# A change to a kernel

A Trainium2 kernel in raw Bass. Each change is traced through the code before it is run; then its result is given, and at the end why.

## The inputs

From the reference program:

~~~python
kernel_name = 'mk_adaln_ffn_d2_seqx_r4_0c89f5'
~~~

The reference program's inputs, by name, type and shape:

~~~text
x: float32 [4, 512, 512]
fside_BxSxS_0: float32 [4, 512, 512]
cond_512: float32 [4, 128]
L0_cond_w: float32 [512]
L0_cond_u: float32 [512]
L0_ffn_gate_w: float32 [8, 512]
L0_ffn_router_bias: float32 [8]
L0_ffn_W1: float32 [8, 512, 352]
L0_ffn_W3: float32 [8, 512, 352]
L0_ffn_W2: float32 [8, 352, 512]
L0_ffn_sw1: float32 [704, 512]
L0_ffn_sw3: float32 [704, 512]
L0_ffn_sw2: float32 [512, 704]
L1_cond_w: float32 [512]
L1_cond_u: float32 [512]
L1_ffn_gate_w: float32 [14, 512]
L1_ffn_cls_w: float32 [14, 512]
L1_ffn_extra_scale: float32 [14]
L1_ffn_extra_bias: float32 [14]
L1_ffn_wg: float32 [14, 352, 512]
L1_ffn_wu: float32 [14, 352, 512]
L1_ffn_wd: float32 [14, 512, 352]
L1_ffn_sg: float32 [704, 512]
L1_ffn_su: float32 [704, 512]
L1_ffn_sd: float32 [512, 704]
~~~

## The kernel

This version passes the check below. Parts that the changes do not touch are left out, as marked.

~~~python
from contextlib import ExitStack
import numpy as np
import concourse.bass as bass
from concourse import mybir
P = 128
B, T, D = 4, 512, 512
N = B * T
NT = N // P
C = D // P
F = 352
FC = -(-F // P)
EXPERTS = (8, 14)
K = 2
SLOTS = tuple(N * K // P + e for e in EXPERTS)
UP = C * 2 * F
WC = UP + FC * D
PIECES = ((0, UP // 2), (UP // 2, UP), (UP, WC))
NP, UPP = len(PIECES), 2
UP_PIECES, DOWN_PIECES = range(UPP), range(UPP, NP)
EM, SM = max(EXPERTS), max(SLOTS)
LAYERS = len(EXPERTS)
NW = LAYERS * B * C
AHEAD_X = 4
SLOT_UNITS = (NT * 2 + EXPERTS[0] - 4) // 4
SLOT_ROUNDS = SLOT_UNITS // 2
LATE = (3, 2, 2)
assert NW // 2 + SLOT_UNITS + sum(LATE) == NW and SLOT_UNITS % 2
E30 = float(np.float32(np.exp(np.float32(30.0))))
def build(nc, x, kt, cond, wdec, ub, gates, bias, scale1, wts, out):
    f32, i32, f32r = mybir.dt.float32, mybir.dt.int32, mybir.dt.float32r
    ALU, ACT, AX = mybir.AluOpType, mybir.ActivationFunctionType, mybir.AxisListType
    ds = bass.ds
    ctx = ExitStack()
    with ctx:
        def sb(name, shape, dt=f32):
            return ctx.enter_context(nc.sbuf_tensor(name, shape, dt))
        def ps(name):
            return ctx.enter_context(nc.psum_tensor(name, [P, 512], f32))
        def sem(name):
            return ctx.enter_context(nc.semaphore(name))
        base_d = nc.dram_tensor("base_d", [N + P, D], f32, kind="Internal").ap()
        x1_d = nc.dram_tensor("x1_d", [N + P, D], f32, kind="Internal").ap()
        acc_d = (x1_d, out)
        xacc = sb("xacc", [P, NT, D])
        ratio = sb("ratio", [P, B, C, T])
        raw = sb("raw", [P, WC])
        w_hi = sb("w_hi", [P, 2 * WC], f32r)
        w_lo = sb("w_lo", [P, 2 * WC], f32r)
        ident = sb("ident", [P, P])
        before = sb("before", [P, P])
        ones = sb("ones", [P, P])
        bTs = sb("bTs", [P, 4 * D])
        bT = [bTs[:, i * D:(i + 1) * D] for i in range(4)]
        xs = bT
        xTh = [sb(f"xTh{i}", [P, C * P], f32r) for i in range(2)]
        xTl = [sb(f"xTl{i}", [P, C * P], f32r) for i in range(2)]
        g = [sb(f"g{i}", [P, FC * P]) for i in range(2)]
        gTh = sb("gTh", [P, FC * P], f32r)
        gTl = sb("gTl", [P, FC * P], f32r)
        yb = [sb(f"yb{i}", [P, D]) for i in range(2)]
        btok = yb
        kb = [sb(f"kb{i}", [P, T]) for i in range(2)]
        ek = [sb(f"ek{i}", [P, T]) for i in range(2)]
        euk = [sb(f"euk{i}", [P, T]) for i in range(2)]
        ekv, eukv = sb("ekv", [P, T]), sb("eukv", [P, T])
        fwd = sb("fwd", [P, T])
        bwd = sb("bwd", [P, T + 1])
        rec = sb("rec", [P, T])
        condb = ekv[:, :].rearrange("p (b n) -> p b n", b=B)
        wl = sb("wl", [P, LAYERS, C])
        ul = sb("ul", [P, NW])
        dec = sb("dec", [P, LAYERS, B, C])
        osc = sb("osc", [P, LAYERS, B, C])
        tf = sb("tf", [P, B])
        dfac, sfac = sb("dfac", [P, B]), sb("sfac", [P, B])
        gw = [sb("gw0", [P, C, EXPERTS[0]]), sb("gw1", [P, C, 2 * EXPERTS[1]])]
        biasb = [sb(f"biasb{l}", [P, EXPERTS[l]]) for l in range(LAYERS)]
        scaleb = sb("scaleb", [P, EXPERTS[1]])
        iota_e = sb("iota_e", [P, EM])
        rows_j = sb("rows_j", [P, NT])
        iota_s = sb("iota_s", [P, SM])
        seg = sb("seg", [P, EM, NT])
        rA, rB, rC, rD = sb("rA", [P, D]), fwd, rec, bTs
        zrow = rA
        oh = [ekv, eukv]
        both = bwd
        m16 = [sb(f"m16{i}", [P, NT]) for i in range(3)]
        cnt = [sb(f"cnt{i}", [P, EM]) for i in range(4)]
        wsel2 = sb("wsel2", [P, K * NT])
        wsel = [wsel2[:, j * NT:(j + 1) * NT] for j in range(K)]
        pos2 = sb("pos2", [P, K * NT])
        pos_i = sb("pos_i", [P, K * NT], i32)
        row_q, slot_s = sb("row_q", [P, K * NT]), sb("slot_s", [P, K * NT])
        iota_q = sb("iota_q", [P, P])
        token1 = sb("token1", [P, K, NT])
        spare1 = sb("spare1", [P, 1])
        flat_ratio = ratio[:, :, :, :].rearrange("p b c t -> p (b c t)")
        in_row = flat_ratio[:, 0:K * NT * P].rearrange("p (k q) -> p k q", k=K * NT)
        def in_slot(l):
            n = SLOTS[l]
            return flat_ratio[:, K * NT * P:K * NT * (P + 2 * n)].rearrange("p (k a s) -> p k a s", k=K * NT, a=2)
        slot_w = sb("slot_w", [P, SM])
        slot_f = sb("slot_f", [P, 2, SM])
        slot_i = sb("slot_i", [P, SM], i32)
        CHANGED, ORD, UPCODE, DOWNCODE, OTHER, BUF = range(6)
        BUF1 = 1024
        tab = sb("tab", [P, 5, SM], i32)
        tabf = sb("tabf", [P, 6, SM])
        chosen = sb("chosen", [P, EM + 2], i32)
        h1 = [ps(f"h1_{i}") for i in range(2)]
        h3 = [ps(f"h3_{i}") for i in range(2)]
        XT, GT, Y, LG = ps("XT"), ps("GT"), ps("Y"), ps("LG")
        params_in = sem("params_in")
        wkv_p_in = sem("wkv_p_in")
        xacc_in = [sem(f"xacc_in{t}") for t in range(NT)]
        consts = sem("consts")
        spare_zero = sem("spare_zero")
        dw_in = [sem(f"dw_in{p}") for p in range(NP)]
        dw_hi, dw_lo = sem("dw_hi"), sem("dw_lo")
        ex_in = [[sem(f"ex_in{l}_{p}") for p in range(NP)] for l in range(LAYERS)]
        ex_hi = [sem(f"ex_hi{l}") for l in range(LAYERS)]
        ex_lo = [sem(f"ex_lo{l}") for l in range(LAYERS)]
        xs_in = [sem(f"xs_in{i}") for i in range(AHEAD_X)]
        y_out = sem("y_out")
        raw_landed = sem("raw_landed")
        acc_out = sem("acc_out")
        k_in = [sem(f"k_in{i}") for i in range(2)]
        base_out = [sem(f"base_out{i}") for i in range(2)]
        h1_ps, h3_ps = sem("h1_ps"), sem("h3_ps")
        silu_sb = sem("silu_sb")
        g_sb = sem("g_sb")
        gT_ps = sem("gT_ps")
# ... lines 133 to 151 left out
        U = [0, 2 * NT + SLOTS[0]]
        X = [0, 2 * NT + SLOTS[0]]
        V = [0, NT + SLOTS[0]]
        W = [0, 3 * NP]
        def static_buffer(m):
            return WC if m // NP % 3 == 1 else 0
        PARTS = {0: (("fin", 1),), 1: (("x", 0),), 2: (("fin", 2),), 3: (("x", 1),), 4: (("fin", 3),),
                 5: (("x", 2),), 7: (("fin", 4), ("x", 3))}
        LAST = {0: (("fin", 1), ("fin", 2), ("fin", 3))}
        AHEAD = 5
        def parts(b, k):
            table = LAST if b == B - 1 else PARTS
            before_k = sum(len(table.get(i, ())) for i in range(k))
            return [(kind, j, b * 8 + (AHEAD + before_k + n)) for n, (kind, j) in enumerate(table.get(k, ()))]
        block = ctx.enter_context(nc.Block())
        @block.sync
        def _(sp):
            def load_w(l, e, p, loaded):
                lo, hi = PIECES[p]
                sp.dma_start(raw[:, lo:hi], wts[l][ds(e, 1), :, lo:hi].rearrange("e p n -> (e p) n")).then_inc(loaded[p], 16)
            def load_x(l, t):
                sp.dma_start(xacc[:, t, :], (x, x1_d)[l][t * P:(t + 1) * P, :]).then_inc(xacc_in[t], 16)
            def store_base(l, t, q):
                sp.wait_ge(xT_sb, q + (2 * NT * l + 1))
                sp.dma_start(base_d[t * P:(t + 1) * P, :], btok[t % 2][:, :]).then_inc(base_out[t % 2], 16)
            def store_acc(l, t):
                sp.wait_ge(y_added, NT * l + t + 2)
                sp.dma_start(acc_d[l][t * P:(t + 1) * P, :], xacc[:, t, :]).then_inc(acc_out, 16)
            def load_ahead(l, s, pieces):
                changed = sp.value_load(tab[0:1, CHANGED, ds(s, 1)])
                with sp.If(changed > 0):
                    o = sp.value_load(tab[0:1, ORD, ds(s, 1)], min_val=0, max_val=EM - 1)
                    e = sp.value_load(chosen[0:1, ds(o + 2, 1)], min_val=0, max_val=EXPERTS[l] - 1)
                    for p in pieces:
                        sp.wait_ge(ex_lo[l], o * NP + (p + 2))
                        load_w(l, e, p, ex_in[l])
            for l in range(LAYERS):
                E, NS = EXPERTS[l], SLOTS[l]
                if l == 0:
                    sp.dma_start(condb, cond.rearrange("p (b n) -> p b n", b=B)).then_inc(wkv_p_in, 16)
                    sp.dma_start(wl[:, :, :], wdec.rearrange("p (l c) -> p l c", l=LAYERS)).then_inc(wkv_p_in, 16)
                    sp.dma_start(ul[:, :], ub).then_inc(wkv_p_in, 16)
                    for p in range(NP):
                        load_w(l, E, p, dw_in)
                    for t in range(4):
                        load_x(l, t)
                    for i in range(2):
                        sp.dma_start(gw[i][:, :, :], gates[i].rearrange("p (c e) -> p c e", c=C)).then_inc(params_in, 16)
                        sp.dma_start(biasb[i][:, :], bias[i]).then_inc(params_in, 16)
                    sp.dma_start(scaleb[:, :], scale1).then_inc(params_in, 16)
                else:
                    o = sp.value_load(tab[0:1, ORD, SLOTS[0] - 1:SLOTS[0]], min_val=0, max_val=EM - 1)
                    for p in range(NP):
                        sp.wait_ge(ex_in[0][p], o * 16 + 32)
                        load_w(l, E, p, dw_in)
                    sp.wait_ge(acc_out, 16 * NT)
                    sp.wait_ge(y_out, 16 * SLOTS[0])
                    for t in range(4):
                        load_x(l, t)
                for p in range(NP):
                    sp.wait_ge(dw_lo, W[l] + p + 1)
                    load_w(l, E + 1, p, dw_in)
                for t in range(4, NT):
                    load_x(l, t)
                if l == 0:
                    sp.wait_ge(consts, 1)
                    for d in (base_d, *acc_d):
                        sp.dma_start(d[N:N + P, :], zrow[:, :]).then_inc(spare_zero, 16)
                store_base(l, 0, 4)
                for b in range(B):
                    for k in range(8):
                        for kind, j, q in parts(b, k):
                            if kind == "fin":
                                store_base(l, b * 4 + j, q)
                        if k % 2:
                            store_acc(l, b * 4 + k // 2)
                        if b == B - 1 and k == 5:
                            sp.wait_ge(routed, l + 1)
                            first = sp.value_load(chosen[0:1, 0:1], min_val=0, max_val=E - 1)
                            for p in range(NP):
                                sp.wait_ge(dw_lo, W[l] + NP + p + 1)
                                load_w(l, first, p, dw_in)
                second = sp.value_load(chosen[0:1, 1:2], min_val=0, max_val=E - 1)
                for p in range(NP):
                    sp.wait_ge(dw_lo, W[l] + 2 * NP + p + 1)
                    load_w(l, second, p, ex_in[l])
                load_ahead(l, 0, UP_PIECES)
                with sp.Fori(0, NS - 1) as s:
                    load_ahead(l, s, DOWN_PIECES)
                    load_ahead(l, s + 1, UP_PIECES)
                load_ahead(l, NS - 1, DOWN_PIECES)
            sp.wait_ge(y_out, 16 * (SLOTS[0] + SLOTS[1]))
            sp.wait_ge(acc_out, 16 * NT * LAYERS)
            sp.wait_ge(spare_zero, 48)
        @block.gpsimd
        def _(pool):
            for n in range(2):
                pool.dma_start(kb[n][:, :], kt[n, :, :]).then_inc(k_in[n], 16)
            nc.gpsimd.memset(zrow[:, :], 0.0).then_inc(consts, 1)
            nc.gpsimd.memset(ones[:, :], 1.0).then_inc(consts, 1)
            nc.gpsimd.memset(ident[:, :], 0.0).then_inc(consts, 1)
            pool.wait_ge(consts, 3)
            nc.gpsimd.affine_select(out=ident[:, :], in_=ident[:, :], compare_op=ALU.not_equal, fill=1.0, base=0,
                                    pattern=[[-1, P]], channel_multiplier=1).then_inc(consts, 1)
            nc.gpsimd.affine_select(out=before[:, :], in_=ones[:, :], compare_op=ALU.is_gt, fill=0.0, base=0,
                                    pattern=[[1, P]], channel_multiplier=-1).then_inc(consts, 1)
            def iota(dst, pattern, base=0, by_row=0):
                nc.gpsimd.iota(dst, pattern, base=base, channel_multiplier=by_row,
                               allow_small_or_imprecise_dtypes=True).then_inc(consts, 1)
            iota(iota_e[:, :], [[1, EM]])
            iota(rows_j[:, :], [[P, NT]])
            iota(iota_s[:, :], [[1, SM]], 1)
            iota(seg[:, :, :], [[0, EM], [1, NT]])
            iota(iota_q[:, :], [[1, P]])
            iota(token1[:, :, :], [[0, K], [P, NT]], 1, 1)
            iota(spare1[:, :], [[1, 1]], N + 1, 1)
            def clamp(n, par):
                pool.wait_ge(exp_k, n + 1)
                pool.sem_inc(pool_on, 1)
                nc.gpsimd.tensor_scalar(ek[par][:, :], ek[par][:, :], E30, None, ALU.min).then_inc(min_k, 1)
                pool.wait_ge(exp_u, n + 1)
                pool.sem_inc(pool_on, 1)
                nc.gpsimd.tensor_scalar(euk[par][:, :], euk[par][:, :], E30, None, ALU.min).then_inc(min_u, 1)
            def products(n, par, load=True):
                pool.wait_ge(min_k, n + 1)
                if not (isinstance(n, int) and n == 0):
                    pool.wait_ge(wkv, n)
                nc.gpsimd.tensor_tensor(ekv[:, :], ek[par][:, :], kb[par][:, :], ALU.mult).then_inc(kv, 1)
                pool.wait_ge(min_u, n + 1)
                nc.gpsimd.tensor_tensor(eukv[:, :], euk[par][:, :], kb[par][:, :], ALU.mult).then_inc(ukv, 1)
                if load:
                    pool.wait_ge(ukv, n + 1)
                    pool.wait_ge(kv, n + 1)
                    pool.dma_start(kb[par][:, :], kt[ds(n + 2, 1), :, :].rearrange("n p t -> (n p) t")).then_inc(k_in[par], 16)
            def add_den(n, par):
                pool.wait_ge(min_u, n + 1)
                pool.wait_ge(den_sum, n + 1)
                nc.gpsimd.tensor_tensor(rec[:, :], rec[:, :], euk[par][:, :], ALU.add).then_inc(den, 1)
            def add_num(n):
                pool.wait_ge(num_sum, n + 1)
                pool.wait_ge(ukv, n + 1)
                nc.gpsimd.tensor_tensor(fwd[:, :], fwd[:, :], eukv[:, :], ALU.add).then_inc(num, 1)
            def gather(l, s):
                if s < AHEAD_X:
                    pool.wait_ge(slots_known, l + 1)
                    pool.wait_ge(x_lo, V[l] + NT)
                    pool.wait_ge(xT_ps, X[l] + 2 * NT)
                    for par in range(2):
                        pool.wait_ge(base_out[par], 16 * (NT // 2) * (l + 1))
                else:
                    pool.wait_ge(xT_ps, X[l] + 2 * NT + s - AHEAD_X + 1)
                if l == 0 and s == 0:
                    pool.wait_ge(spare_zero, 48)
                nc.gpsimd.indirect_dma_start(xs[s % AHEAD_X], None, base_d[:, :],
                                             bass.IndirectOffsetOnAxis(ap=slot_i[:, s:s + 1], axis=0)).then_inc(xs_in[s % AHEAD_X], 16)
            def add_rows(l, s):
                pool.wait_ge(y_copied, l * SLOTS[0] + s + 1)
                if s == 0:
                    pool.wait_ge(acc_out, 16 * NT * (l + 1))
                if l or s:
                    pool.wait_ge(y_out, 16 * (l * SLOTS[0] + s))
                nc.gpsimd.indirect_dma_start(acc_d[l][:, :], bass.IndirectOffsetOnAxis(ap=slot_i[:, s:s + 1], axis=0),
                                             yb[s % 2][:, :], None, compute_op=ALU.add).then_inc(y_out, 16)
# ... lines 315 to 320 left out
            for l in range(LAYERS):
                NS = SLOTS[l]
# ... lines 323 to 325 left out
                    if s + AHEAD_X < NS:
                        gather(l, s + AHEAD_X)
                    if s:
                        add_rows(l, s - 1)
                    n, k = NW // 2 + (s - 2) // 4, (s - 2) % 4
                    if l == 0 and 2 <= s < 2 + 4 * SLOT_UNITS:
                        if k == 0:
                            products(n, n % 2, load=n + 2 < NW)
                        elif k == 1:
                            add_den(n, n % 2)
                        elif k == 2:
                            add_num(n)
                            clamp(n + 1, (n + 1) % 2)
                add_rows(l, NS - 1)
                if l == 0:
                    for n in range(NW - sum(LATE), NW):
                        products(n, n % 2, load=n + 2 < NW)
                        add_den(n, n % 2)
                        add_num(n)
                        if n + 1 < NW:
                            clamp(n + 1, (n + 1) % 2)
            o = pool.value_load(tab[0:1, ORD, NS - 1:NS], min_val=0, max_val=EM - 1)
            for p in range(NP):
                pool.wait_ge(ex_in[LAYERS - 1][p], o * 16 + 32)
                pool.sem_inc(raw_landed, 1)
        @block.scalar
        def _(act):
            def exps(n, par):
                act.wait_ge(k_in[par], 16 * (n // 2 + 1) if isinstance(n, int) else n * 8 + (16 - 8 * par))
                if not (isinstance(n, int) and n < 2):
                    act.wait_ge(wkv, n - 1)
                nc.scalar.activation(ek[par][:, :], kb[par][:, :], ACT.Exp).then_inc(exp_k, 1)
                nc.scalar.activation(euk[par][:, :], kb[par][:, :], ACT.Exp, bias=ul[:, ds(n, 1)]).then_inc(exp_u, 1)
            def part(l, kind, t, j, q):
                if kind == "x":
                    act.wait_ge(xT_ps, q + (X[l] + 1))
                    if t >= 4:
                        act.wait_ge(x_lo, t + (V[l] - 3))
                    nc.scalar.activation(bT[j], XT[:, :], ACT.Tanh, scale=0.5).then_inc(xT_sb, 1)
                else:
                    act.wait_ge(xT_ps, q + (X[l] + 1))
                    par = j % 2
                    if t >= 2:
                        act.wait_ge(base_out[par], 16 * (l * NT // 2 + t // 2))
                    elif l:
                        act.wait_ge(y_out, 16 * SLOTS[0])
                    nc.scalar.activation(btok[par][:, :], XT[:, :], ACT.Copy).then_inc(xT_sb, 1)
            def split_tile(l, t, j):
                act.wait_ge(bT_sb, t + (NT * l + 1))
                if t >= 2:
                    act.wait_ge(h3_ps, t * 2 + (U[l] - 1))
                elif l:
                    act.wait_ge(h3_ps, U[l])
                nc.scalar.activation(xTh[j % 2][:, :], bT[j % 4], ACT.Copy).then_inc(x_hi, 1)
            def silu(u, par):
                act.wait_ge(h1_ps, u + 1)
                nc.scalar.activation(g[par][:, 0:F], h1[par][:, 0:F], ACT.Silu).then_inc(silu_sb, 1)
            def split_g(u):
                act.wait_ge(gT_ps, u + 1)
                nc.scalar.activation(gTh[:, :], GT[:, 0:FC * P], ACT.Copy).then_inc(gT_hi, 1)
            def split_slot(l, s, par):
                act.wait_ge(xT_ps, s + (X[l] + 2 * NT + 1))
                if isinstance(s, int) and s == 0:
                    act.wait_ge(h3_ps, U[l] + 2 * NT - 2)
                else:
                    act.wait_ge(h3_ps, s + (U[l] + 2 * NT - 1))
                nc.scalar.activation(xTh[par][:, :], XT[:, :], ACT.Copy).then_inc(x_hi, 1)
            def copy_y(l, s, par, first=False):
                act.wait_ge(unit_done, U[l] + 2 * NT + s + 1)
                if first:
                    act.wait_ge(base_out[par], 16 * (NT // 2) * (l + 1))
                    act.wait_ge(slots_known, l + 1)
                else:
                    act.wait_ge(y_out, 16 * l * SLOTS[0] + 16 * (s - 1))
                nc.scalar.activation(yb[par][:, :], Y[:, :], ACT.Copy, scale=slot_w[:, ds(s, 1)]).then_inc(y_copied, 1)
            def static_hi(m):
                p, (lo, hi), at = m % NP, PIECES[m % NP], static_buffer(m)
                act.wait_ge(dw_in[p], 16 * (m // NP + 1))
                nc.scalar.activation(w_hi[:, at + lo:at + hi], raw[:, lo:hi], ACT.Copy).then_inc(dw_hi, 1)
            def changed(s):
                return act.value_load(tab[0:1, CHANGED, ds(s, 1)])
            def split_w(l, s, pieces, is_changed):
                with act.If(is_changed > 0):
                    o = act.value_load(tab[0:1, ORD, ds(s, 1)], min_val=0, max_val=EM - 1)
                    at = act.value_load(tab[0:1, OTHER, ds(s, 1)], min_val=0, max_val=WC)
                    for p in pieces:
                        lo, hi = PIECES[p]
                        act.wait_ge(ex_in[l][p], o * 16 + 16)
                        act.sem_inc(act_on, 1)
                        nc.scalar.activation(w_hi[:, ds(at + lo, hi - lo)], raw[:, lo:hi], ACT.Copy).then_inc(ex_hi[l], 1)
            act.wait_ge(wkv_p_in, 48)
            nc.scalar.activation(wl[:, :, :], wl[:, :, :], ACT.Exp).then_inc(astep, 1)
            act.wait_ge(astep, 1)
            nc.scalar.activation(wl[:, :, :], wl[:, :, :], ACT.Exp, scale=-1.0).then_inc(astep, 1)
            act.wait_ge(step, 1)
            nc.scalar.activation(tf[:, :], tf[:, :], ACT.Tanh, scale=0.5).then_inc(astep, 1)
            for n in range(2):
                exps(n, n)
            for l in range(LAYERS):
                NS = SLOTS[l]
                if l:
                    act.wait_ge(unit_done, U[l])
                    for m in range(NP):
                        static_hi(W[l] + m)
                    for t in range(4):
                        part(l, "x", t, t, t)
                else:
                    for m in range(NP):
                        static_hi(m)
                    exps(2, 0)
                    for t in range(2):
                        part(l, "x", t, t, t)
                    for m in range(NP, 2 * NP - 1):
# ... lines 439 to 450 left out
                def batch(b):
                    for k in range(8):
# ... lines 453 to 467 left out
                        if l == 0 and k % 2 == 0 and not last:
                            exps(b * C + (C + k // 2 + 1), (k // 2 + 1) % 2)
                        for n, at in enumerate(((0, 0), (0, 3), (0, 6), (1, 0), (1, 4), (2, 0)), NW - sum(LATE) + 1):
                            if l and at == (b, k):
                                exps(n, n % 2)
                        if last and k == 0:
                            route(l)
                def route(l):
                    n = NT * EXPERTS[l]
                    act.wait_ge(rt_dve, 3 * l + 1)
                    if l == 0:
                        nc.scalar.activation(rB[:, 0:n], rA[:, 0:n], ACT.Tanh, scale=0.5).then_inc(rt_act, 1)
                    else:
                        nc.scalar.activation(rB[:, 0:n].rearrange("p (t e) -> p t e", t=NT),
                                             rA[:, 0:2 * n].rearrange("p (t e) -> p t e", t=NT)[:, :, EM:], ACT.Tanh, scale=0.5).then_inc(rt_act, 1)
                        act.wait_ge(rt_dve, 6)
                        nc.scalar.activation(rB[:, 0:n], rB[:, 0:n], ACT.Exp).then_inc(rt_act, 1)
# ... lines 485 to 530 left out
        def _(dve):
            done = {"n": 0}
            def link(ins):
                done["n"] += 1
                ins.then_inc(step, 1)
                dve.wait_ge(step, done["at"] + done["n"])
            done["at"] = 0
            def enter(i, per_round):
                done["base"], done["outer"], done["n"] = done["n"], done["at"], 0
                done["at"] = i * per_round + done["base"]
            def leave(rounds, per_round):
                assert done["n"] == per_round, done["n"]
                done["at"], done["n"] = done["outer"], done["base"] + rounds * per_round
            flat_dec = dec[:, :, :, :].rearrange("p l b c -> p (l b c)")
            flat_osc = osc[:, :, :, :].rearrange("p l b c -> p (l b c)")
            WKV_LINKS = 5
            def wkv_part(n, par, q, part):
                dec_n, osc_n = flat_dec[:, ds(n, 1)], flat_osc[:, ds(n, 1)]
                if part in (1, 3):
                    src = ek[par] if part == 1 else ekv
# ... lines 551 to 570 left out
                else:
                    dve.wait_ge(num, n + 1)
                    nc.vector.scalar_tensor_tensor(flat_ratio[:, ds(q * T, T)], fwd[:, :], osc_n, rec[:, :],
                                                   ALU.mult, ALU.mult).then_inc(wkv, 1)
            def finish(l, t, b, j):
                dve.wait_ge(xT_sb, use_x(t, b, j) + (2 * NT * l + 1))
                if l == 0:
                    dve.wait_ge(wkv, b * C + C)
                else:
                    dve.wait_ge(wkv, NW // 2 + b * C + C)
                nc.vector.scalar_tensor_tensor(bT[j].rearrange("p (c t) -> p c t", c=C), bT[j].rearrange("p (c t) -> p c t", c=C), 1.0,
                                               ratio[:, ds(b, 1), :, j * P:(j + 1) * P].rearrange("p a c t -> p (a c) t"),
                                               ALU.add, ALU.mult).then_inc(bT_sb, 1)
            def use_x(t, b, j):
                if t < 4:
                    return t
                return (b - 1) * 8 + (AHEAD + (1, 3, 5, 7)[j])
            def split_tile(l, t, j):
                dve.wait_ge(x_hi, t + (V[l] + 1))
                nc.vector.tensor_tensor(xTl[j % 2][:, :], bT[j % 4], xTh[j % 2][:, :].bitcast(f32), ALU.subtract).then_inc(x_lo, 1)
            def split_slot(l, s, par):
                dve.wait_ge(x_hi, s + (V[l] + NT + 1))
                nc.vector.tensor_tensor(xTl[par][:, :], XT[:, :], xTh[par][:, :].bitcast(f32), ALU.subtract).then_inc(x_lo, 1)
            def split_g(u):
                dve.wait_ge(gT_hi, u + 1)
                nc.vector.tensor_tensor(gTl[:, :], GT[:, 0:FC * P], gTh[:, :].bitcast(f32), ALU.subtract).then_inc(gT_lo, 1)
            def static_lo(m):
                p, (lo, hi), at = m % NP, PIECES[m % NP], static_buffer(m)
                dve.wait_ge(dw_hi, m + 1)
                nc.vector.tensor_tensor(w_lo[:, at + lo:at + hi], raw[:, lo:hi],
                                        w_hi[:, at + lo:at + hi].bitcast(f32), ALU.subtract).then_inc(dw_lo, 1)
            def changed(s):
                return dve.value_load(tab[0:1, CHANGED, ds(s, 1)])
            def split_w(l, s, pieces, is_changed):
                with dve.If(is_changed > 0):
                    o = dve.value_load(tab[0:1, ORD, ds(s, 1)], min_val=0, max_val=EM - 1)
                    at = dve.value_load(tab[0:1, OTHER, ds(s, 1)], min_val=0, max_val=WC)
                    for p in pieces:
                        lo, hi = PIECES[p]
                        dve.wait_ge(ex_hi[l], o * NP + (p + 1))
                        nc.vector.tensor_tensor(w_lo[:, ds(at + lo, hi - lo)], raw[:, lo:hi],
                                                w_hi[:, ds(at + lo, hi - lo)].bitcast(f32), ALU.subtract).then_inc(ex_lo[l], 1)
            def gate(u, par):
                dve.wait_ge(silu_sb, u + 1)
                dve.wait_ge(h3_ps, u + 1)
                nc.vector.tensor_tensor(g[par][:, 0:F], g[par][:, 0:F], h3[par][:, 0:F], ALU.mult).then_inc(g_sb, 1)
            def add_shared(l, t):
                dve.wait_ge(unit_done, U[l] + 2 * t + 2)
                dve.wait_ge(xacc_in[t], 16 * (l + 1))
                nc.vector.tensor_tensor(xacc[:, t, :], xacc[:, t, :], Y[:, :], ALU.add).then_inc(y_added, 1)
            v3 = lambda l, a: a[:, 0:NT * EXPERTS[l]].rearrange("p (t e) -> p t e", t=NT)
            wide = lambda l, a: a[:, :].rearrange("p (t a) -> p t a", a=1).to_broadcast([P, NT, EXPERTS[l]])
            row = lambda l, a: a[:, 0:EXPERTS[l]].rearrange("p (a e) -> p a e", a=1).to_broadcast([P, NT, EXPERTS[l]])
            def route_scores(l):
                E = EXPERTS[l]
                n = NT * E
                a3, b3, c3 = v3(l, rA), v3(l, rB), v3(l, rC)
                dve.wait_ge(logits, NT * (l + 1))
                if l == 0:
                    dve.wait_ge(spare_zero, 48)
                    nc.vector.tensor_copy(rA[:, 0:n], LG[:, 0:n]).then_inc(rt_dve, 1)
                    dve.wait_ge(rt_act, 1)
                    link(nc.vector.tensor_scalar(b3, b3, 0.5, 0.5, ALU.mult, ALU.add))
                    link(nc.vector.tensor_tensor(a3, b3, row(0, biasb[0]), ALU.add))
# ... lines 635 to 650 left out
            def route_choose(l, j):
                a3, b3, c3 = v3(l, rA), v3(l, rB), v3(l, rC)
                link(nc.vector.tensor_reduce(m16[0][:, :], a3, AX.X, ALU.max))
                link(nc.vector.tensor_tensor(c3, a3, wide(l, m16[0]), ALU.is_equal))
                link(nc.vector.tensor_scalar(c3, c3, -float(EM), float(EM), ALU.mult, ALU.add))
                link(nc.vector.tensor_tensor(c3, c3, row(l, iota_e), ALU.add))
                link(nc.vector.tensor_reduce(m16[1][:, :], c3, AX.X, ALU.min))
# ... lines 658 to 664 left out
                if l == 0 and j + 1 == K:
                    link(nc.vector.tensor_tensor(m16[0][:, :], wsel[0], wsel[1], ALU.add))
                    link(nc.vector.tensor_scalar(m16[0][:, :], m16[0][:, :], 1e-12, None, ALU.max))
                    link(nc.vector.reciprocal(m16[1][:, :], m16[0][:, :]))
                    nc.vector.tensor_tensor(wsel[0], wsel[0], m16[1][:, :], ALU.mult)
                    link(nc.vector.tensor_tensor(wsel[1], wsel[1], m16[1][:, :], ALU.mult))
            te = lambda l, a: a[:, 0:NT * EXPERTS[l]].rearrange("p (t e) -> p t e", t=NT)
            et = lambda l, a: a[:, 0:NT * EXPERTS[l]].rearrange("p (e t) -> p e t", e=EXPERTS[l])
            def place_tables(l):
                E, NS = EXPERTS[l], SLOTS[l]
                over = lambda a, n: a[:, 0:E].rearrange("p (a e) -> p a e", a=1).to_broadcast([P, n, E])
                by_slot = lambda n: iota_s[:, 0:n].rearrange("p (s a) -> p s a", a=1).to_broadcast([P, n, E])
                counts, ntiles, ends, filled = cnt
                dve.wait_ge(rt_pe, 2 * l + 1)
                link(nc.vector.tensor_copy(et(l, rA), LG[:, 256:256 + NT * E].rearrange("p (t e) -> p e t", t=NT)))
                link(nc.vector.tensor_tensor_scan(rC[:, 0:NT * E], seg[:, :, :].rearrange("p e t -> p (e t)")[:, 0:NT * E],
                                                  rA[:, 0:NT * E], 0.0, ALU.mult, ALU.add))
                link(nc.vector.tensor_copy(counts[:, 0:E], et(l, rC)[:, :, NT - 1]))
                link(nc.vector.tensor_tensor(et(l, rB), counts[:, 0:E].rearrange("p (e a) -> p e a", a=1).to_broadcast([P, E, NT]),
                                             rows_j[:, :].rearrange("p (a t) -> p a t", a=1).to_broadcast([P, E, NT]), ALU.is_gt))
                link(nc.vector.tensor_reduce(ntiles[:, 0:E], et(l, rB), AX.X, ALU.add))
                link(nc.vector.tensor_tensor_scan(ends[:, 0:E], ones[:, 0:E], ntiles[:, 0:E], 0.0, ALU.mult, ALU.add))
                link(nc.vector.tensor_scalar(counts[:, 0:E], ntiles[:, 0:E], 1.0, None, ALU.min))
                link(nc.vector.tensor_tensor_scan(filled[:, 0:E], ones[:, 0:E], counts[:, 0:E], 0.0, ALU.mult, ALU.add))
                NO = EM + 2
                ro = rD[:, 0:NO * E].rearrange("p (s e) -> p s e", s=NO)
                link(nc.vector.tensor_tensor(ro, by_slot(NO), over(filled, NO), ALU.is_gt))
                link(nc.vector.tensor_reduce(rB[:, 0:NO], ro, AX.X, ALU.add))
                nc.vector.tensor_scalar(chosen[:, :], rB[:, 0:NO], float(E - 1), None, ALU.min)
                rs = rD[:, 0:NS * E].rearrange("p (s e) -> p s e", s=NS)
                link(nc.vector.tensor_tensor(rs, by_slot(NS), over(ends, NS), ALU.is_gt))
                link(nc.vector.tensor_tensor(rs, rs, over(counts, NS), ALU.mult))
                link(nc.vector.tensor_reduce(rB[:, 0:NS], rs, AX.X, ALU.add))
                link(nc.vector.tensor_scalar(filled[:, E - 1:E], filled[:, E - 1:E], -1.0, None, ALU.add))
                order, changed = tabf[:, ORD, 0:NS], tabf[:, CHANGED, 0:NS]
                link(nc.vector.tensor_scalar(order, rB[:, 0:NS], filled[:, E - 1:E], None, ALU.min))
                nc.vector.memset(tabf[:, CHANGED, 0:1], 0.0)
                link(nc.vector.tensor_tensor(tabf[:, CHANGED, 1:NS], tabf[:, ORD, 1:NS], tabf[:, ORD, 0:NS - 1], ALU.subtract))
                link(nc.vector.tensor_scalar(rB[:, 0:NS], changed, -2.0, 1.0, ALU.mult, ALU.add))
                link(nc.vector.tensor_tensor_scan(tabf[:, BUF, 0:NS], rB[:, 0:NS], changed, 0.0, ALU.mult, ALU.add))
                nc.vector.tensor_scalar(tabf[:, OTHER, 0:NS], tabf[:, BUF, 0:NS], -float(WC), float(WC), ALU.mult, ALU.add)
                link(nc.vector.tensor_scalar(rB[:, 0:NS], iota_s[:, 0:NS], ends[:, E - 1:E], None, ALU.is_le))
                link(nc.vector.tensor_scalar(tabf[:, DOWNCODE, 0:NS], order, float(NP), 1.0, ALU.mult, ALU.add))
                link(nc.vector.tensor_scalar(tabf[:, UPCODE, 0:NS], tabf[:, DOWNCODE, 0:NS], float(UPP - NP), 1.0, ALU.add, ALU.max))
                for r in (UPCODE, DOWNCODE):
                    link(nc.vector.scalar_tensor_tensor(tabf[:, r, 0:NS], tabf[:, BUF, 0:NS], float(BUF1), tabf[:, r, 0:NS], ALU.mult, ALU.add))
                    link(nc.vector.tensor_tensor(tabf[:, r, 0:NS], tabf[:, r, 0:NS], rB[:, 0:NS], ALU.mult))
                link(nc.vector.memset(tabf[:, CHANGED, 0:1], 1.0))
                nc.vector.tensor_copy(tab[:, :, 0:NS], tabf[:, 0:BUF, 0:NS]).then_inc(routed, 1)
                link(nc.vector.tensor_tensor(ntiles[:, 0:E], ends[:, 0:E], ntiles[:, 0:E], ALU.subtract))
            def place_tokens(l):
                E = EXPERTS[l]
# ... lines 717 to 730 left out
            def each(a, n):
                return a[:, :].rearrange("p (k a) -> p k a", a=1).to_broadcast([P, K * NT, n])
            def mark_rows(l):
                link(nc.vector.tensor_tensor(in_row, iota_q[:, :].rearrange("p (a q) -> p a q", a=1).to_broadcast([P, K * NT, P]),
                                             each(row_q, P), ALU.is_equal))
            def mark_slots(l):
                NS = SLOTS[l]
                by_token, by_weight = in_slot(l)[:, :, 0, :], in_slot(l)[:, :, 1, :]
                link(nc.vector.scalar_tensor_tensor(by_token, iota_s[:, 0:NS].rearrange("p (a s) -> p a s", a=1).to_broadcast([P, K * NT, NS]),
                                                    -1.0, each(slot_s, NS), ALU.add, ALU.is_equal))
                link(nc.vector.tensor_tensor(by_weight, by_token, each(wsel2, NS), ALU.mult))
                nc.vector.tensor_tensor(by_token, by_token, each(token1[:, :, :].rearrange("p k t -> p (k t)"), NS),
                                        ALU.mult).then_inc(rt_dve, 1)
            def know_slots(l):
                NS = SLOTS[l]
                dve.wait_ge(rt_pe, 2 * l + 2)
                spare, token = slot_f[:, 0, 0:NS], slot_f[:, 1, 0:NS]
                nc.vector.tensor_copy(slot_w[:, 0:NS], LG[:, NS:2 * NS])
                nc.vector.tensor_scalar(spare, LG[:, 0:NS], 0.0, None, ALU.is_equal)
                link(nc.vector.tensor_scalar(token, LG[:, 0:NS], -1.0, None, ALU.add))
                link(nc.vector.scalar_tensor_tensor(token, spare, spare1[:, :], token, ALU.mult, ALU.add))
                nc.vector.tensor_copy(slot_i[:, 0:NS], token).then_inc(slots_known, 1)
# ... lines 753 to 763 left out
            over_c = lambda a: a[:, :].rearrange("p (b a) -> p b a", a=1).to_broadcast([P, B, C])
            for l in range(LAYERS):
                nc.vector.tensor_tensor(dec[:, l, :, :], over_c(dfac),
                                        wl[:, l, :].rearrange("p (a c) -> p a c", a=1).to_broadcast([P, B, C]), ALU.mult)
# ... lines 768 to 777 left out
            def late_turns(b, turn):
                todo = LATE[b] * 7
                return range(todo * min(turn, 14) // 14, todo * min(turn + 1, 14) // 14)
            turns = [range(2 * i, 2 * (i + 1)) for i in range(14)] + [range(0)] * 2
            for l in range(LAYERS):
                NS = SLOTS[l]
# ... lines 784 to 794 left out
                def wkv_turn(b, turn):
                    if l == 0:
                        first, parts_of = b * C + C, turns[turn]
                    else:
                        first, parts_of = NW - sum(LATE[b:]), late_turns(b, turn)
                    for i in parts_of:
                        n = first + i // 7
                        wkv_part(n, n % 2, n - l * NW // 2, i % 7 + 1)
# ... lines 803 to 884 left out
        def _(pe):
            def part(l, kind, t, j, q):
# ... lines 887 to 891 left out
                if kind == "x":
                    pe.wait_ge(xacc_in[t], 16 * (l + 1))
                    src = xacc[:, t, :]
                else:
                    n = EXPERTS[0] if l == 0 else 2 * EXPERTS[1]
                    pe.wait_ge(bT_sb, t + (NT * l + 1))
                    src = bT[j % 4]
                    for c in range(C):
                        last = nc.tensor.matmul(LG[:, ds(t * n, n)], src[:, c * P:(c + 1) * P], gw[l][:, c, :], start=(c == 0), stop=(c == C - 1))
                    last.then_inc(logits, 1)
                for c in range(C):
                    last = nc.tensor.transpose(XT[:, c * P:(c + 1) * P], src[:, c * P:(c + 1) * P], ident[:, :])
                last.then_inc(xT_ps, 1)
            def up(par, xpar, buf):
                for ps_, off, s in ((h1, 0, h1_ps), (h3, F, h3_ps)):
                    for c in range(C):
                        at = buf * WC + c * 2 * F + off
                        hi, lo = (a[xpar][:, c * P:(c + 1) * P] for a in (xTh, xTl))
                        nc.tensor.matmul(ps_[par][:, 0:F], hi, w_hi[:, at:at + F], start=(c == 0), stop=False)
                        nc.tensor.matmul(ps_[par][:, 0:F], hi, w_lo[:, at:at + F], start=False, stop=False)
                        last = nc.tensor.matmul(ps_[par][:, 0:F], lo, w_hi[:, at:at + F], start=False, stop=(c == C - 1))
                    last.then_inc(s, 1)
            def transpose_g(u, par):
                pe.wait_ge(g_sb, u + 1)
                for j in range(FC):
                    last = nc.tensor.transpose(GT[:, j * P:(j + 1) * P], g[par][:, j * P:(j + 1) * P], ident[:, :])
                last.then_inc(gT_ps, 1)
            def down(u, buf, first, last_of):
                at = lambda j: buf * WC + UP + j * D
                for j in range(FC):
                    hi = gTh[:, j * P:(j + 1) * P]
                    nc.tensor.matmul(Y[:, :], hi, w_hi[:, at(j):at(j) + D], start=(first and j == 0), stop=False)
                    nc.tensor.matmul(Y[:, :], hi, w_lo[:, at(j):at(j) + D], start=False, stop=False)
                pe.wait_ge(gT_lo, u + 1)
                for j in range(FC):
                    last = nc.tensor.matmul(Y[:, :], gTl[:, j * P:(j + 1) * P], w_hi[:, at(j):at(j) + D],
                                            start=False, stop=(last_of and j == FC - 1))
                last.then_inc(unit_done, 1)
            def transpose_slot(l, s, at):
                pe.wait_ge(xs_in[at], (s - at) * (16 // AHEAD_X) + (16 + 16 * (l * SLOTS[0] // AHEAD_X)))
                if isinstance(s, int) and s == 0:
                    pe.wait_ge(xT_sb, 2 * NT * (l + 1))
                else:
                    pe.wait_ge(x_lo, s + (V[l] + NT))
                for c in range(C):
                    last = nc.tensor.transpose(XT[:, c * P:(c + 1) * P], xs[at][:, c * P:(c + 1) * P], ident[:, :])
                last.then_inc(xT_ps, 1)
            pe.wait_ge(consts, 12)
            pe.wait_ge(params_in, 80)
            for l in range(LAYERS):
                NS = SLOTS[l]
# ... lines 943 to 947 left out
                def weights(n):
                    pe.wait_ge(dw_lo, W[l] + n)
                def shared_up(u, k, t):
                    if k % 2 == 0:
                        pe.wait_ge(x_lo, t + (V[l] + 1))
                    up(k % 2, k // 2 % 2, k % 2)
                def batch(b):
                    last = b == B - 1
                    for k in range(8):
                        u = b * 8 + (U[l] + k)
                        todo = parts(b, k)
                        if last and k == 7:
                            pe.wait_ge(rt_dve, 3 if l == 0 else 8)
                            NS = SLOTS[l]
# ... lines 962 to 982 left out
                        if last and k == 1:
                            pe.wait_ge(rt_dve, 2 if l == 0 else 7)
                            n = NT * EXPERTS[l]
                            nc.tensor.matmul(LG[:, 0:n], before[:, :], both[:, 0:n], start=True, stop=True)
                            nc.tensor.matmul(LG[:, 256:256 + n], ones[:, :], both[:, 0:n], start=True, stop=True).then_inc(rt_pe, 1)
# ... lines 988 to 994 left out
                def load(row, s):
                    return pe.value_load(tab[0:1, row, ds(s, 1)])
                def slot_up(s, par, code):
                    pe.wait_ge(x_lo, s + (V[l] + NT + 1))
# ... lines 999 to 1052 left out
def pack_experts(up, gate, down):
    e = up.shape[0]
    both = np.concatenate([gate, up], axis=2).reshape(e, C, P, 2 * F).transpose(0, 2, 1, 3).reshape(e, P, UP)
    padded = np.zeros((e, FC * P, D), np.float32)
    padded[:, :F] = down
    low = padded.reshape(e, FC, P, D).transpose(0, 2, 1, 3).reshape(e, P, FC * D)
    return np.ascontiguousarray(np.concatenate([both, low], axis=2))
def kernel(x, fside_BxSxS_0, cond_512, L0_cond_w, L0_cond_u, L0_ffn_gate_w, L0_ffn_router_bias, L0_ffn_W1,
# ... lines 1061 to 1067 left out
    rep = lambda v, n: np.ascontiguousarray(np.broadcast_to(np.tile(a(v), n), (P, n * a(v).size)))
# ... lines 1069 to 1071 left out
    ins = {
        "x": a(x).reshape(N, D),
        "kt": np.ascontiguousarray(np.concatenate([k] * LAYERS)),
        "cond": rep(a(cond_512).reshape(-1), 1),
        "wdec": np.ascontiguousarray(np.concatenate([chan(L0_cond_w), chan(L1_cond_w)], axis=1)),
# ... lines 1077 to 1092 left out
    ap = {n: nc.dram_tensor(f"in_{n}", v.shape, mybir.dt.float32, kind="ExternalInput").ap() for n, v in ins.items()}
    out = nc.dram_tensor("out_x", (N + P, D), mybir.dt.float32, kind="ExternalOutput").ap()
# ... lines 1095 to 1099 left out
~~~

## The check

Each version is built for the chip and then run in the instruction-level simulator with its race detector on. The run must end, and the outputs must be finite and agree with the reference within bounds. A version can fail by a data race, a semaphore race, a deadlock, NaN or inf, wrong values, a read of memory that it has not written, or a refusal by the build. The simulator fills memory that was never written with NaN and refuses most reads of bytes that still belong to an earlier tile.

## Change 1, to the kernel above

~~~diff
--- before.py
+++ after.py
@@ -41,9 +41,11 @@
         base_d = nc.dram_tensor("base_d", [N + P, D], f32, kind="Internal").ap()
         x1_d = nc.dram_tensor("x1_d", [N + P, D], f32, kind="Internal").ap()
         acc_d = (x1_d, out)
-        xacc = sb("xacc", [P, NT, D])
+        xacc_raw = sb("xacc_raw", [P, NT * D + WC])
+        xacc = xacc_raw[:, 0:NT * D].rearrange("p (t d) -> p t d", t=NT)
+        raw = xacc_raw[:, NT * D:NT * D + WC]
+        RAW1 = NT * D - WC
         ratio = sb("ratio", [P, B, C, T])
-        raw = sb("raw", [P, WC])
         w_hi = sb("w_hi", [P, 2 * WC], f32r)
         w_lo = sb("w_lo", [P, 2 * WC], f32r)
         ident = sb("ident", [P, P])
@@ -106,7 +108,7 @@
         BUF1 = 1024
         tab = sb("tab", [P, 5, SM], i32)
         tabf = sb("tabf", [P, 6, SM])
-        chosen = sb("chosen", [P, EM + 2], i32)
+        chosen = sb("chosen", [P, EM + 3], i32)
         h1 = [ps(f"h1_{i}") for i in range(2)]
         h3 = [ps(f"h3_{i}") for i in range(2)]
         XT, GT, Y, LG = ps("XT"), ps("GT"), ps("Y"), ps("LG")
@@ -181,10 +183,13 @@
                 changed = sp.value_load(tab[0:1, CHANGED, ds(s, 1)])
                 with sp.If(changed > 0):
                     o = sp.value_load(tab[0:1, ORD, ds(s, 1)], min_val=0, max_val=EM - 1)
-                    e = sp.value_load(chosen[0:1, ds(o + 2, 1)], min_val=0, max_val=EXPERTS[l] - 1)
+                    e = sp.value_load(chosen[0:1, ds(o + 3, 1)], min_val=0, max_val=EXPERTS[l] - 1)
+                    at = sp.value_load(tab[0:1, OTHER, ds(s, 1)], min_val=0, max_val=WC)
                     for p in pieces:
+                        lo, hi = PIECES[p]
                         sp.wait_ge(ex_lo[l], o * NP + (p + 2))
-                        load_w(l, e, p, ex_in[l])
+                        sp.dma_start(xacc_raw[:, ds(at + (RAW1 + lo), hi - lo)],
+                                     wts[l][ds(e, 1), :, lo:hi].rearrange("e p n -> (e p) n")).then_inc(ex_in[l][p], 16)
             for l in range(LAYERS):
                 E, NS = EXPERTS[l], SLOTS[l]
                 if l == 0:
@@ -202,7 +207,7 @@
                 else:
                     o = sp.value_load(tab[0:1, ORD, SLOTS[0] - 1:SLOTS[0]], min_val=0, max_val=EM - 1)
                     for p in range(NP):
-                        sp.wait_ge(ex_in[0][p], o * 16 + 32)
+                        sp.wait_ge(ex_in[0][p], o * 16 + 48)
                         load_w(l, E, p, dw_in)
                     sp.wait_ge(acc_out, 16 * NT)
                     sp.wait_ge(y_out, 16 * SLOTS[0])
@@ -235,6 +240,12 @@
                 for p in range(NP):
                     sp.wait_ge(dw_lo, W[l] + 2 * NP + p + 1)
                     load_w(l, second, p, ex_in[l])
+                third = sp.value_load(chosen[0:1, 2:3], min_val=0, max_val=E - 1)
+                sp.wait_ge(acc_out, 16 * NT * (l + 1))
+                for p in range(NP):
+                    lo, hi = PIECES[p]
+                    sp.dma_start(xacc_raw[:, RAW1 + lo:RAW1 + hi],
+                                 wts[l][ds(third, 1), :, lo:hi].rearrange("e p n -> (e p) n")).then_inc(ex_in[l][p], 16)
                 load_ahead(l, 0, UP_PIECES)
                 with sp.Fori(0, NS - 1) as s:
                     load_ahead(l, s, DOWN_PIECES)
@@ -346,7 +357,7 @@
                             clamp(n + 1, (n + 1) % 2)
             o = pool.value_load(tab[0:1, ORD, NS - 1:NS], min_val=0, max_val=EM - 1)
             for p in range(NP):
-                pool.wait_ge(ex_in[LAYERS - 1][p], o * 16 + 32)
+                pool.wait_ge(ex_in[LAYERS - 1][p], o * 16 + 48)
                 pool.sem_inc(raw_landed, 1)
         @block.scalar
         def _(act):
@@ -412,7 +423,7 @@
                         lo, hi = PIECES[p]
                         act.wait_ge(ex_in[l][p], o * 16 + 16)
                         act.sem_inc(act_on, 1)
-                        nc.scalar.activation(w_hi[:, ds(at + lo, hi - lo)], raw[:, lo:hi], ACT.Copy).then_inc(ex_hi[l], 1)
+                        nc.scalar.activation(w_hi[:, ds(at + lo, hi - lo)], xacc_raw[:, ds(at + (RAW1 + lo), hi - lo)], ACT.Copy).then_inc(ex_hi[l], 1)
             act.wait_ge(wkv_p_in, 48)
             nc.scalar.activation(wl[:, :, :], wl[:, :, :], ACT.Exp).then_inc(astep, 1)
             act.wait_ge(astep, 1)
@@ -608,7 +619,7 @@
                     for p in pieces:
                         lo, hi = PIECES[p]
                         dve.wait_ge(ex_hi[l], o * NP + (p + 1))
-                        nc.vector.tensor_tensor(w_lo[:, ds(at + lo, hi - lo)], raw[:, lo:hi],
+                        nc.vector.tensor_tensor(w_lo[:, ds(at + lo, hi - lo)], xacc_raw[:, ds(at + (RAW1 + lo), hi - lo)],
                                                 w_hi[:, ds(at + lo, hi - lo)].bitcast(f32), ALU.subtract).then_inc(ex_lo[l], 1)
             def gate(u, par):
                 dve.wait_ge(silu_sb, u + 1)
@@ -686,7 +697,7 @@
                 link(nc.vector.tensor_tensor_scan(ends[:, 0:E], ones[:, 0:E], ntiles[:, 0:E], 0.0, ALU.mult, ALU.add))
                 link(nc.vector.tensor_scalar(counts[:, 0:E], ntiles[:, 0:E], 1.0, None, ALU.min))
                 link(nc.vector.tensor_tensor_scan(filled[:, 0:E], ones[:, 0:E], counts[:, 0:E], 0.0, ALU.mult, ALU.add))
-                NO = EM + 2
+                NO = EM + 3
                 ro = rD[:, 0:NO * E].rearrange("p (s e) -> p s e", s=NO)
                 link(nc.vector.tensor_tensor(ro, by_slot(NO), over(filled, NO), ALU.is_gt))
                 link(nc.vector.tensor_reduce(rB[:, 0:NO], ro, AX.X, ALU.add))
~~~

### Trace

1. The hunks in order.
 - Allocation: `xacc` and `raw` become views of `xacc_raw`. With `NT * D` = 8192 and `WC` = 2816 + 1536 = 4352, `raw` is columns 8192..12544. `RAW1` = 3840.
 - `chosen` grows from 16 to 17 columns.
 - `load_ahead` (sync queue): the expert index moves from `o + 2` to `o + 3`. The destination becomes `xacc_raw` at `at + RAW1 + lo`, still incrementing `ex_in[l][p]`.
 - Layer 1 static load: the wait on `ex_in[0][p]` rises from `o * 16 + 32` to `o * 16 + 48`.
 - After the second expert: `third` is read, `acc_out` is awaited, and three DMAs go to `xacc_raw[:, RAW1 + lo:RAW1 + hi]`, incrementing `ex_in[l][p]`.
 - Pool tail: the same +48 threshold.
 - Scalar and vector `split_w`: the source is read at `at + RAW1 + lo`.
 - `NO` becomes 17.

2. Space and bounds. The merged buffer has the size of the two old ones, and `chosen` adds 4 bytes. The largest dynamic access is `at` = 4352, piece 2: 4352 + 3840 + 4352 = 12544, exactly the width. With `at` = 0 the region is 3840..8192, inside `xacc`. The largest `chosen` index is 13 + 3 = 16, below 17. `ro` needs 17 * 14 = 238 columns of `rD` (2048), and `rB` needs 17 of 512. All fit.

3. Do buffer and expert match? `BUF[0]` is 0, because `tabf[:, CHANGED, 0:1]` is zero when the scan runs, so `OTHER[0]` = 4352. The static round for `first` is m = 6..8, where `m // NP % 3` = 2 gives weight buffer 0. At slot 0, `ORD` = 0 and `CHANGED` = 1, so the split reads `xacc_raw` from 8192. That is `raw`, where `load_w(l, second, p, ex_in[l])` wrote. At the next changed slot, `ORD` = 1 and `OTHER` = 0, so the split reads from 3840, where `third` was written. At `ORD` = 2 it reads from 8192, where `load_ahead` at order 0 put `chosen[3]`. The expert and address mapping is right for every order.

4. Is a staging half overwritten before it is read? `load_ahead` at order o waits `ex_lo[l] >= o * NP + (p + 2)`. `DOWNCODE` is `order * NP + 1`, consistent with one initial increment of `ex_lo`; the line that makes it is not printed. With that increment, the wait means the vector split of expert o+1, piece p, has completed. Vector itself waited on `ex_hi`, so the scalar read is complete too. The half written is the half just split. This closes with that wait.

5. Does the third load overwrite live `xacc` rows? Columns 3840..8192 cover the second half of t = 7 and t = 8..15. The new `sp.wait_ge(acc_out, 16 * NT * (l + 1))` makes every store land first, and each store waited on `y_added`. Those stores were already issued earlier on the same program, so the wait forms no visible cycle.

6. Does layer 1's `load_x` overwrite staging data in use? Layer 0 issues second, third, and one load for each order 0..olast. That is olast + 3 loads per piece, or `olast * 16 + 48`, which the changed wait demands. Each later load followed the split of its half's previous occupant. The last two loaded experts are never split. `load_x` for t = 0..3 stays below column 2048, and t >= 4 comes after this wait. The same total fits the pool tail. This closes with `o * 16 + 48`.

7. What do the intermediate waits on `ex_in[l][p]` mean now? Previously the load of expert o+2 was issued only after the split of o+1. That split had itself waited for its load, so at most one DMA per semaphore was in flight. The new sequence, for p = 0, is:
 - `load_w(l, second, p, ex_in[l])` issues DMA A, +16.
 - sync waits for `acc_out`, which counts stores and not A.
 - sync issues DMA B for `third`, +16 on the same `ex_in[l][0]`.
 - scalar, at slot 0, runs `act.wait_ge(ex_in[l][p], o * 16 + 16)`, that is >= 16.
 No wait on `ex_in` or `ex_lo` stands between A and B on sync. Between them are only `dw_lo` waits, for static pieces, and the `acc_out` wait.

8. Could queue order save it? The Trainium skill's DMA page says completion is not FIFO per issuing engine, and that two DMAs in flight sharing one semaphore let the later one's early engine completions fill the count of the earlier; it advises one semaphore per in-flight slot. Value 16 can therefore be reached with part of A's count and part of B's, while scalar reads `raw`, A's destination. Both DMAs being issued by sync does not order their completions.

9. Does it recur? At order 0, piece 0, after `ex_lo >= 2`, sync issues DMA C for `chosen[3]` on `ex_in[l][0]`. DMA B may still be outstanding, since neither the split of second nor sync waited for 32. Scalar's next changed slot waits for 32, which A + C can meet without B, and it then reads columns from 3840. A middle trip at order 2 has the same form: the wait for 48 can be met by the load meant for 64. Only the final `+48` waits demand every increment outstanding.

10. Do other sequences guard against this? `k_in`, `base_out`, `xs_in` and `dw_in` are split by slot, parity or piece, and their refills follow the consumer. The two new staging halves instead share one semaphore per piece, with no parity. The bytes concerned are also unordered against A's write, so a data race is a consequence. The ambiguous wait is the root.

11. Weighing. Bounds, the expert and address mapping, the tail totals and reuse of `xacc` all close. The remaining fault is certain in the program's ordering and present already at the first slot of layer 0: a wait for 16 on `ex_in[0][0]` that increments of either the second or the third expert's DMA can meet. Values may well come out right in simulated time, so wrong values rank below it. The forecast is a report of a semaphore race on `ex_in`, with a data race on the staging columns as the runner-up.

Verdict before the run: it fails with a semaphore race (chance of passing: 9 in 100).

### Result

The version failed with a semaphore race.

~~~text
SemaphoreRace: Activation (I-2882) waits for semaphore $125 ex_in0_0 >= 16, which can be met by SP (I-195) (incremented it to 16) and also by SP (I-222) (incremented it to 32): on hardware the wait may pass after either.
~~~

## Trying a fix

Step 7 found it: the wait `ex_in0_0 >= 16` of Activation (I-2882) can count SP (I-195), DMA A for `second`, or SP (I-222), DMA B for `third`. Step 9's recurrence needs the same cure: sync must see every earlier load of a piece land before issuing the next.

~~~diff
--- before.py
+++ after.py
@@ -189,4 +189,5 @@
                         lo, hi = PIECES[p]
                         sp.wait_ge(ex_lo[l], o * NP + (p + 2))
+                        sp.wait_ge(ex_in[l][p], o * 16 + 32)
                         sp.dma_start(xacc_raw[:, ds(at + (RAW1 + lo), hi - lo)],
                                      wts[l][ds(e, 1), :, lo:hi].rearrange("e p n -> (e p) n")).then_inc(ex_in[l][p], 16)
@@ -245,4 +246,5 @@
                 for p in range(NP):
                     lo, hi = PIECES[p]
+                    sp.wait_ge(ex_in[l][p], 16)
                     sp.dma_start(xacc_raw[:, RAW1 + lo:RAW1 + hi],
                                  wts[l][ds(third, 1), :, lo:hi].rearrange("e p n -> (e p) n")).then_inc(ex_in[l][p], 16)
~~~

Before order o loads a piece, `o + 2` loads of it have been issued, so `o * 16 + 32` is reachable; the first new wait needs 16. Each later increment then follows those that a consumer's wait counted. No new cycle appears, since the awaited DMAs are already issued. Both staging halves remain. The remaining risks are registers on sync, left-out lines and a second race on the merged buffer. Chance of passing: 77 in 100.

The patched version passed the check.

The pass confirms that the race on `ex_in0_0` is gone and that no second fault showed; the patched version was not run on a chip. The patch cures the fault and keeps both staging halves. It gives up having two loads of one piece in flight together. The run's message concerned the load of `third`; no run tested the wait in `load_ahead` alone, so that hunk is not proven necessary.

## Why change 1 failed

The deciding rule comes from the Trainium skill's page on DMA bandwidth and descriptors: completion is not first-in-first-out per issuer, and two DMAs in flight on one semaphore can fill each other's count. Before the change, `ex_lo` protected these waits, since a load was issued only once the previous arrival was split. A chip could be harmed, with scalar copying a partly stale `raw` into `w_hi` (not run).

The trace in hindsight. The forecast was right, and steps 7 and 8 decided it. Recounted: `WC` is 2816 + 1536 = 4352, `RAW1` is 3840, and the far end is 4352 + 3840 + 4352 = 12544. Loads per piece are olast + 3, hence `o * 16 + 48`. Step 4 leaned on an initial `ex_lo` increment that is not printed, and said so. The recurrence in step 9 is not in the message, but the wait for `o * 16 + 32` in `load_ahead` addresses it. The data race named as runner-up has the same cause, and the check reported none in the patched version. Its pass also fits the closings on space, mapping and tail totals within the simulator.

To carry over. When a change deepens a DMA prefetch from one buffer to two, look at every wait that counts only some of the DMAs on a completion semaphore. Each increment that such a wait does not count must be ordered after the wait, or after the increments that it counts; here the issuer's wait for the earlier count, before it issues the next load, gives that order. Otherwise the wait for the partial count is ambiguous. DMAs may share a semaphore in flight where the only wait is for their total.
